# A change to a kernel

A Trainium2 kernel in raw Bass. Each change is traced through the code before it is run; then its result is given, and at the end why.

## The inputs

The reference program's inputs, by name, type and shape:

~~~text
x: float32 [4, 256, 256]
ctx_1024: float32 [4, 4096, 256]
mask_Bx1xSxS2_if1: int32 [4, 1, 256, 4096]
L0_xattn_Wv: float32 [16, 16]
L0_xattn_Wk: float32 [16, 16]
L0_xattn_Wq: float32 [16, 16]
L0_xattn_Wo: float32 [256, 256]
L0_xattn_bo: float32 [256]
L0_attn_Wq: float32 [256, 256]
L0_attn_bq: float32 [256]
L0_attn_Wk: float32 [256, 256]
L0_attn_bk: float32 [256]
L0_attn_Wv: float32 [256, 256]
L0_attn_bv: float32 [256]
L0_attn_Wo: float32 [256, 256]
L0_attn_bo: float32 [256]
L0_ffn_Wg: float32 [256, 8]
L0_ffn_We: float32 [256, 256]
L0_ffn_be: float32 [256]
L1_xattn_w_q: float32 [256, 256]
L1_xattn_w_k: float32 [256, 256]
L1_xattn_w_v: float32 [256, 256]
L1_attn_norm_w: float32 [256]
L1_attn_norm_b: float32 [256]
L1_attn_fwd_in_proj_w: float32 [512, 128]
L1_attn_fwd_conv_w: float32 [256, 1, 4]
L1_attn_fwd_conv_b: float32 [256]
L1_attn_fwd_x_proj_w: float32 [40, 256]
L1_attn_fwd_dt_proj_w: float32 [256, 8]
L1_attn_fwd_dt_proj_b: float32 [256]
L1_attn_fwd_A_log: float32 [256, 16]
L1_attn_fwd_D: float32 [256]
L1_attn_fwd_out_proj_w: float32 [128, 256]
L1_attn_bwd_in_proj_w: float32 [512, 128]
L1_attn_bwd_conv_w: float32 [256, 1, 4]
L1_attn_bwd_conv_b: float32 [256]
L1_attn_bwd_x_proj_w: float32 [40, 256]
L1_attn_bwd_dt_proj_w: float32 [256, 8]
L1_attn_bwd_dt_proj_b: float32 [256]
L1_attn_bwd_A_log: float32 [256, 16]
L1_attn_bwd_D: float32 [256]
L1_attn_bwd_out_proj_w: float32 [128, 256]
L1_ffn_tile_sigs: float32 [8, 256]
L1_ffn_W: float32 [8, 256, 256]
L1_ffn_b: float32 [8, 256]
~~~

## The kernel

This version passes the check below. Parts that the changes do not touch are left out, as marked.

~~~python
import math
from contextlib import ExitStack
import concourse.bass as bass
from concourse import mybir
ALU = mybir.AluOpType
ACT = mybir.ActivationFunctionType
AX = mybir.AxisListType
F32 = mybir.dt.float32
BF16 = mybir.dt.bfloat16
I32 = mybir.dt.int32
U32 = mybir.dt.uint32
P = 128
B, S, E, SK = 4, 256, 256, 4096
H, D = 16, 16
# ... lines 15 to 56 left out
LEAD = 3
FIRST_P = -(H + LEAD)
CROSS_PER = 4
# ... lines 60 to 80 left out
MASK_PIECE = 1024
MASK_PIECES = B * S * SK // (P * MASK_PIECE) // B
SMALLEST, LARGEST = 1.0e-12, 1.0e12
def cross_it(p, slot):
    m = CROSS_PER * (p - FIRST_P) + slot
# ... lines 86 to 96 left out
def due_before(name, p, slot):
    return due(name, p, slot - 1) if slot else due(name, p - 1, CROSS_PER - 1)
def ctx_unit(p, slot, first=0):
    for b in range(B):
        i = CROSS_PER * (p - CTX_P[b]) + slot - first
# ... lines 102 to 112 left out
def attention(nc, a, X, ps, ident, tops, rows, out):
    ctx, sb, sem = scope(nc, "attn")
    with ctx:
# ... lines 116 to 126 left out
        mstage = [region(8 + i).bitcast(I32) for i in range(2)]
# ... lines 128 to 169 left out
        mjunk = cut(early, 5248, 512).bitcast(BF16)
        mzero = sb("mzero", [P, B, MASK_PIECES])
# ... lines 172 to 279 left out
        mask_loaded, mask_checked = [sem(f"mask_loaded{i}") for i in range(2)], sem("mask_checked")
# ... lines 281 to 298 left out
        gen = {n: sem(f"gen_{n}") for n in ("scores", "copied", "taken", "shifted", "exp", "value_placed", "pv", "acc", "turned", "turn", "heads", "step")}
# ... lines 300 to 313 left out
        def _(pe):
# ... lines 315 to 354 left out
            def general_batch(b, m):
# ... lines 356 to 372 left out
                for g in range(GROUPS):
# ... lines 374 to 379 left out
                    if g:
                        pe.wait_ge(s_["turn"], g)
# ... lines 382 to 391 left out
                pe.wait_ge(s_["turn"], GROUPS)
# ... lines 393 to 663 left out
            for p in range(FIRST_P, LAST_P):
                done = p - 1
                for slot in range(CROSS_PER):
# ... lines 667 to 671 left out
                    elif cross_it(p, slot - 1) == CROSS_ITS - 1 or (slot == 0 and cross_it(p - 1, CROSS_PER - 1) == CROSS_ITS - 1):
# ... lines 673 to 701 left out
                    if slot == 3:
                        n = (p - FIRST_P) // CROSS_PER - 1
                        if (p - FIRST_P) % CROSS_PER == 0 and 0 <= n < B * GROUPS and n % GROUPS < GROUPS - 1:
# ... lines 705 to 771 left out
                    for b in range(B):
                        n = CROSS_PER * (p - SSM_P[b] - 12) + slot - 1
                        if 0 <= n < EX:
                            ffn_products(b, n)
        @block.sync
        def _(sp):
            x = a["x"].rearrange("b (t p) d -> b p t d", p=P)
            def load_group(n):
                b, g = n // GROUPS, n % GROUPS
                if n >= 2:
                    sp.wait_ge(scores_made, 2 * PAIRS_OF_KT * (n - 1))
                else:
                    sp.wait_ge(kx_zeroed, n + 1)
                for j in range(HG):
                    r = g % 2 * 64 + j * D
                    sp.dma_start(kx[n % 2][32 * j:32 * j + D, :], a["ctxT"][b * C + g // 2, r:r + D, :]).then_inc(k_loaded[n % 2], 16)
                if n:
                    sp.wait_ge(values_ready, n)
                sp.dma_start(region(2), a["ctxV"][n]).then_inc(v_loaded, 16)
            def load_mask(i):
                b, piece = i // MASK_PIECES, i % MASK_PIECES
                if i >= 2:
                    sp.wait_ge(mask_checked, i - 1)
                part = a["maskT"][b].rearrange("k q -> (k q)").rearrange("(p n) -> p n", p=P)
                sp.dma_start(mstage[i % 2], part[:, piece * MASK_PIECE:(piece + 1) * MASK_PIECE]).then_inc(mask_loaded[i % 2], 16)
            sp.dma_start(X[:, 0:T, :], x[0]).then_inc(x_loaded[0], 16)
            sp.dma_start(w16[:, 0, :], a["wq0"]).then_inc(fold_loaded, 16)
            sp.dma_start(w16[:, 1, :], a["wk0"]).then_inc(fold_loaded, 16)
            for b in range(1, B):
                sp.dma_start(X[:, b * T:(b + 1) * T, :], x[b]).then_inc(x_loaded[b], 16)
            load_group(0)
            sp.dma_start(wo0[:], a["wo0T"].rearrange("(c p) n -> p c n", p=P)).then_inc(wo_loaded, 16)
            sp.dma_start(bo0[:], a["bo0"].partition_broadcast(P)).then_inc(wo_loaded, 16)
            sp.wait_ge(fold_copied, 1)
            sp.wait_ge(zeroed, 2)
            for gc in range(2):
                for j in range(HG):
                    r = 64 * gc + D * j
                    sp.dma_start(Mpad[r:r + D, gc, 32 * j:32 * j + D], m16[:]).then_inc(m_placed, 16)
            for h in range(P // D):
                sp.dma_start(Vbd[h * D:(h + 1) * D, h * D:(h + 1) * D], a["wv0"]).then_inc(v_placed, 16)
            sp.wait_ge(w_zeroed, 4)
            for w, name in ((wq, "wq1T"), (wk, "wk1T")):
                for c in range(C):
                    sp.dma_start(w[:, c, :, :, 0:D].rearrange("p g j d -> p (g j) d"),
                                 a[name][c * P:(c + 1) * P, :].rearrange("p (h d) -> p h d", d=D)).then_inc(w_loaded, 16)
            for w, name in ((bv, "bv1"), (bo, "bo1")):
                sp.dma_start(w[:], a[name].partition_broadcast(P)).then_inc(w_loaded, 16)
            for w, name in ((wv, "wv1T"), (wo, "wo1T")):
                sp.dma_start(w[:], a[name].rearrange("(c p) n -> p c n", p=P)).then_inc(w_loaded, 16)
            for w, name in ((bq, "bq1"), (bk, "bk1")):
                for j in range(HG):
                    sp.dma_start(w[32 * j:32 * j + D, :], a[name][j]).then_inc(w_loaded, 16)
            for w, name in ((wq2, "wq2"), (wk2, "wk2"), (wv2, "wv2T")):
                sp.dma_start(w[:], a[name].rearrange("(c p) n -> p c n", p=P)).then_inc(ctx_w_loaded, 16)
            sp.dma_start(wg[:], a["wg"].rearrange("(c p) n -> p c n", p=P)).then_inc(moe_loaded, 16)
            sp.dma_start(we[:], a["we"].rearrange("(c p) n -> p c n", p=P)).then_inc(moe_loaded, 16)
            sp.dma_start(be[:], a["be"].partition_broadcast(P)).then_inc(moe_loaded, 16)
            for i in range(2):
                load_mask(i)
# ... lines 832 to 838 stand in the diff
                b, m = n // CTX_CHUNKS, n % CTX_CHUNKS
                if n >= CHUNKS_HELD:
                    sp.wait_ge(c_scores, T * (n - CHUNKS_HELD + 1))
                for c in range(C):
                    sp.dma_start(ck[n % CHUNKS_HELD][:, c, :], a["ctxT"][b * C + c, :, m * 512:(m + 1) * 512]).then_inc(ck_loaded[n % CHUNKS_HELD], 16)
            def load_values(n):
                b, w = n // CTX_CHUNKS, n % CTX_CHUNKS
                if n >= CHUNKS_HELD:
                    sp.wait_ge(c_pv, T * (n - CHUNKS_HELD + 1))
                sp.dma_start(cv[n % CHUNKS_HELD], a["ctx"][b, w * 512:(w + 1) * 512, :].rearrange("(k p) d -> p k d", p=P)).then_inc(cv_loaded[n % CHUNKS_HELD], 16)
            def load_states(i, half):
                n = i * N_HALF + half
                if half == 0:
                    sp.wait_ge(rows_stored, 16 * (i + 1))
                if n >= BC_HELD:
                    sp.wait_ge(hc_ready, n - BC_HELD + 1)
                elif n == 0:
                    sp.wait_ge(s_made, B * H)
                elif n == 2:
                    sp.wait_ge(pm_ready, B * H)
                part = rows[i].rearrange("(j n) s -> j (n s)", j=2)[:, 2 * half * S:(2 * half + 2) * S]
                sp.dma_start(bc[n % BC_HELD].rearrange("p j n s -> p j (n s)"), part.partition_broadcast(P)).then_inc(bc_loaded[n % BC_HELD], 16)
            sp.wait_ge(scores_made, 2 * PAIRS_OF_KT * (B * GROUPS - 1))
            for n in range(CHUNKS_HELD):
                load_keys(n)
            sp.wait_ge(misc_taken, misc["heads", B - 1] + 1)
            sp.wait_ge(pv_done, CROSS_ITS)
            for w, name in ((win, "win"), (wx, "wx"), (wout, "wout"), (alog, "alog"), (cw, "cw"), (cb, "cb"), (bdt, "bdt"), (dcol, "dcol")):
                sp.dma_start(w, a[name]).then_inc(ssm_loaded, 16)
            for w, name in ((nw, "nw"), (nb, "nb")):
                sp.dma_start(w, a[name].partition_broadcast(P)).then_inc(ssm_loaded, 16)
            sp.dma_start(wdt[32:32 + RANK], a["wdt"]).then_inc(ssm_loaded, 16)
            for n in range(CHUNKS_HELD):
                load_values(n)
            sp.dma_start(sig, a["sigT"].rearrange("(c p) n -> p c n", p=P)).then_inc(ffn_loaded, 16)
            sp.dma_start(fbias[0:EX, :], a["bias3"]).then_inc(ffn_loaded, 16)
            for c in range(C):
                sp.dma_start(w3[:, c], a["w3"][:, c * P:(c + 1) * P, :].rearrange("x p n -> p x n")).then_inc(ffn_loaded, 16)
            for p in range(CTX_P[0], LAST_P):
                for slot in range(CROSS_PER):
                    for b in range(B):
                        i = CROSS_PER * (p - CTX_P[b]) + slot - T
                        if i % T == 0 and 0 <= i < CTX_UNITS and b * CTX_CHUNKS + i // T + CHUNKS_HELD < B * CTX_CHUNKS:
                            load_keys(b * CTX_CHUNKS + i // T + CHUNKS_HELD)
                        i -= CTX_TURN + 1
                        if i % T == 0 and 0 <= i < CTX_UNITS and b * CTX_CHUNKS + i // T + CHUNKS_HELD < B * CTX_CHUNKS:
                            load_values(b * CTX_CHUNKS + i // T + CHUNKS_HELD)
                    if slot == 3:
                        for i in passes(-3, p):
                            sp.wait_ge(misc_taken, misc["xd", i] + 1)
                            sp.dma_start(rows[i], xd[0:2 * N_STATE, i % 2, :]).then_inc(rows_stored, 16)
                    if slot >= 2:
                        for i, half in halves(-2, p, slot % 2):
                            load_states(i, half)
                    if slot == 0:
                        for b in batches(15, p):
                            sp.wait_ge(y_used, EX * (b + 1))
                            sp.dma_start(out[b].rearrange("(t p) d -> p t d", p=P), X[:, b * T:(b + 1) * T, :]).then_inc(stored, 16)
            sp.wait_ge(stored, 16 * B)
        @block.gpsimd
        def _(pool):
# ... lines 900 to 908 left out
            def find_bad(b):
                pool.wait_ge(mask_checked, MASK_PIECES * (b + 1))
                step(pool.tensor_tensor(mfold[:, 0:4], mzero[:, b, 0:4], mzero[:, b, 4:8], ALU.add))
                step(pool.tensor_tensor(mfold[:, 0:2], mfold[:, 0:2], mfold[:, 2:4], ALU.add))
                step(pool.tensor_tensor(mfold[:, 4:5], mfold[:, 0:1], mfold[:, 1:2], ALU.add))
# ... lines 914 to 916 left out
                pool.tensor_scalar(bad[:], mfold[:, 6:7], -1.0, 1.0, ALU.mult, ALU.add).then_inc(bad_ready, 1)
            def general_batch(b):
# ... lines 919 to 931 left out
                def masked(it, steps):
                    n = it * 8 + steps
                    pool.tensor_scalar(gneg[:], gm[:], 0.0, None, ALU.is_equal).then_inc(s_["step"], 1)
                    pool.wait_ge(s_["step"], n + 1)
                    pool.sem_inc(passed, 1)
                    pool.tensor_scalar(gkeep[:], gneg[:], -1.0, 1.0, ALU.mult, ALU.add).then_inc(s_["step"], 1)
# ... lines 938 to 944 left out
                    pool.tensor_tensor(gs[:], gs[:], neg4, ALU.add).then_inc(s_["step"], 1)
                    pool.wait_ge(s_["step"], n + 5)
                    pool.sem_inc(passed, 1)
                for g in range(GROUPS):
# ... lines 949 to 983 left out
                    pool.wait_ge(s_["turn"], g + 1)
# ... lines 985 to 996 left out
            def keep_top(p):
# ... lines 998 to 1001 left out
                pool.tensor_scalar(pm[:], work[:, i], LOW, None, ALU.is_equal).then_inc(sel_ready, 1)
# ... lines 1003 to 1037 left out
            pool.tensor_tensor(X[:], X[:], bo0[:].unsqueeze(1).to_broadcast([P, ROWS, E]), ALU.add).then_inc(bo0_added, 1)
            roots = [B]
            for p in range(FIRST_P, LAST_P):
# ... lines 1041 to 1051 left out
                n = (p - FIRST_P) // CROSS_PER + 1
                if (p - FIRST_P) % CROSS_PER == 1 and n < B * GROUPS:
                    place_values(n)
                if ending and d == 2:
                    root(roots[0])
                    roots[0] += 1
                    pool.wait_ge(xn_ready, h + 1)
                    pool.tensor_tensor(X[:, h * T:(h + 1) * T], X[:, h * T:(h + 1) * T], bo[:].unsqueeze(1).to_broadcast([P, T, E]), ALU.add).then_inc(bo_added, 1)
                for b in due_after("out", p):
                    root(roots[0])
                    roots[0] += 1
                for b in due_after("logits", p):
                    if b < B - 1:
                        pool.wait_ge(oh_ready, b + 1)
                        total = ohsum[:, b + 1, :]
                        step(pool.tensor_tensor(total, oh[:, T * b, :], oh[:, T * b + 1, :], ALU.add))
                        if b:
                            step(pool.tensor_tensor(total, total, ohsum[:, b, :], ALU.add))
                        pool.sem_inc(ohsum_ready, 1)
                for b in due_after("place", p):
                    root(roots[0])
                    roots[0] += 1
                if p == CTX_P[0] + 3:
                    for i in range(2):
                        pool.memset(decay[i], 0.0).then_inc(ssm_zeroed, 1)
                    step(pool.memset(mirror, 0.0))
                    pool.affine_select(out=mirror, in_=mirror, compare_op=ALU.not_equal, fill=1.0, base=1 - P,
                                       pattern=[[1, P]], channel_multiplier=1).then_inc(ssm_consts, 1)
                    pool.wait_ge(ffn_loaded, FFN_LOADS)
                    step(pool.tensor_scalar(below, sig, 0.0, None, ALU.is_lt))
                    step(pool.tensor_scalar(sig, sig, 0.0, None, ALU.is_gt))
                    pool.tensor_tensor(sig, sig, below, ALU.subtract).then_inc(ssm_consts, 1)
                for b in batches(-6, p):
                    root(roots[0])
                    root(roots[0] + 1)
                    roots[0] += 2
                    pool.wait_ge(xs_ready, b + 1)
                    pool.wait_ge(ssm_loaded, SSM_LOADS)
                    step(pool.tensor_tensor(xs, xs, nw.unsqueeze(1).to_broadcast([P, T, E]), ALU.mult))
                    pool.tensor_tensor(xs, xs, nb.unsqueeze(1).to_broadcast([P, T, E]), ALU.add).then_inc(xs2_ready, 1)
                if p == SSM_P[0] - 4:
                    pool.wait_ge(misc_taken, misc["qk", B - 1, GROUPS - 1] + 1)
                    for i in range(2):
                        pool.memset(xcp[i][:, :, 0:TAPS - 1], 0.0).then_inc(ssm_zeroed, 1)
                for b in batches(9, p):
                    root(roots[0])
                    roots[0] += 1
        @block.scalar
        def _(act):
            def cross_exp(m):
                if m >= 2:
                    act.wait_ge(pv_done, m - 1)
                for i in range(2):
                    act.wait_ge(scores_made, 2 * m + i + 1)
                    first = unit_bank(2 * m + i)
                    act.activation(probs[m % 2][:, 2 * i:2 * i + 2], ps[:, first:first + 2, :], ACT.Exp, scale=1.0 / 16.0).then_inc(exp_done, 1)
            def copy_acc(n):
                b, g = n // GROUPS, n % GROUPS
                act.wait_ge(pv_done, PAIRS_OF_KT * (n + 1))
# ... lines 1111 to 1119 stand in the diff
            def take_qk(b, g):
                act.wait_ge(misc_made, misc["qk", b, g] + 1)
                act.activation(qT[:, g, :], M_[:, 0:S], ACT.Identity, bias=bq[:, g:g + 1])
                act.activation(kT[:, g, :], M_[:, S:2 * S], ACT.Identity, bias=bk[:, g:g + 1]).then_inc(misc_taken, 1)
            def take_scores(p):
                act.wait_ge(s_made, p + 1)
                if p >= 2:
                    act.wait_ge(picked, PICKS * (p - 2) + 4)
                act.copy(s[:, p % 2].rearrange("p t k -> p (t k)"), S_).then_inc(s_copied, 1)
            def soft(p):
                i = p % 2
                act.wait_ge(picked, PICKS * p + 2)
                act.mul(nmax[:], top[:, :, 0, 0], -0.25).then_inc(nmax_ready, 1)
                act.wait_ge(nmax_ready, p + 1)
                if p >= 2:
                    act.wait_ge(pm_ready, p - 1)
                for t in range(T):
                    act.activation(e[:, i, t], s[:, i, t], ACT.Exp, scale=0.25, bias=nmax[:, t:t + 1]).then_inc(e_ready, 1)
                act.wait_ge(e_ready, T * (p + 1))
            def take_pT(p):
                act.wait_ge(pm_turned, p + 1)
                if p:
                    act.wait_ge(misc_made, misc["sums", p - 1] + 1)
                act.copy(pT[:].rearrange("p t k q -> p (t k q)"), T_).then_inc(pT_ready, 1)
            def take_sums(p):
                b, g, j = where(p)
                if j == 0 and p:
                    act.wait_ge(ao_ready, GROUPS * b + g)
                take_misc(sums[:, :, j, :], M_[:, 0:T * VP].rearrange("p (t v) -> p t v", t=T), "sums", p)
            def general_batch(b):
                s_ = {**gen, **gen_dma[b]}
                def copy(it):
                    act.wait_ge(s_["scores"], it + 1)
                    act.copy(gs[:], slots[:, :, 0:S]).then_inc(s_["copied"], 1)
                def exp(nth):
                    act.wait_ge(s_["shifted"], nth + 1)
                    act.activation(gs[:], gs[:], ACT.Exp, scale=1.0 / 16.0).then_inc(s_["exp"], 1)
                for g in range(GROUPS):
                    first = 2 * g * KT
                    if g == 0:
                        copy(0)
                    with act.Fori(0 if g else 1, KT) as k:
                        act.wait_ge(s_["taken"], k + g * KT)
                        copy(k + first)
                    act.wait_ge(s_["taken"], (g + 1) * KT)
                    if g == 0:
                        copy(KT)
                        exp(0)
                    with act.Fori(0 if g else 1, KT) as k:
                        act.wait_ge(s_["pv"], k + g * KT)
                        copy(k + (first + KT))
                        exp(k + g * KT)
                    act.wait_ge(s_["pv"], (g + 1) * KT)
                    act.copy(gacc[:], M_[:, 0:S]).then_inc(s_["acc"], 1)
                    act.wait_ge(s_["turned"], g + 1)
                    if g:
                        act.wait_ge(s_["heads"], g)
                    act.copy(gturn[:].rearrange("p t j v -> p (t j v)"), M_[:, 0:S]).then_inc(s_["turn"], 1)
# ... lines 1178 to 1185 left out
            def ctx_exp(b, m):
                if m == 0:
                    act.wait_ge(c_nmax, b + 1)
                for t in range(T):
                    part = sc[:, t, m * 1024:(m + 1) * 1024]
                    act.activation(part, part, ACT.Exp, scale=1.0 / 16.0, bias=cmax[:, t:t + 1], accum_out=cden[:, t, m:m + 1]).then_inc(c_exp, 1)
# ... lines 1192 to 1197 left out
            def soften(i):
# ... lines 1199 to 1202 left out
                for k in range(C):
                    ins = act.activation(xcp[d][:, k, TAPS - 1:], xcs[d][:, k, :], ACT.Identity, scale=dcol[:, d, k:k + 1])
# ... lines 1205 to 1210 left out
                act.copy(xd[0:40, d, :], M_[0:40, 0:S]).then_inc(misc_taken, 1)
            def make_log(i):
                d = i % 2
                act.wait_ge(misc_made, misc["dt", i] + 1)
                act.activation(cvv[d][:, 0, :], M_[:, 0:S], ACT.Identity, bias=bdt[:, d, 0:1]).then_inc(act_step, 1)
                act.activation(cvv[d][:, 1, :], M_[:, S:2 * S], ACT.Identity, bias=bdt[:, d, 1:2]).then_inc(misc_taken, 1)
                act.wait_ge(act_step, 3 * i + 1)
                act.wait_ge(misc_taken, misc["dt", i] + 1)
                act.activation(dt[d], cvv[d], ACT.Abs).then_inc(act_step, 1)
                act.wait_ge(act_step, 3 * i + 2)
                act.activation(dt[d], dt[d], ACT.Exp, scale=-1.0).then_inc(act_step, 1)
                act.wait_ge(act_step, 3 * i + 3)
                act.activation(dt[d], dt[d], ACT.Ln, bias=1.0).then_inc(l_ready, 1)
            def decays(i, half):
                n, d = i * N_HALF + half, i % 2
                if half == 0:
                    act.wait_ge(dt_ready, i + 1)
                if n == 0:
                    act.wait_ge(ssm_zeroed, 4)
                    act.wait_ge(a_ready, 1)
                if n >= 2:
                    act.wait_ge(scanned, n - 1)
                for j in range(2):
                    for k in range(C):
                        state = 2 * half + j
                        ins = act.activation(decay[n % 2][:, j, k, 1:S], dt[d][:, k, 1:S], ACT.Exp, scale=A[:, d, k, state:state + 1])
                ins.then_inc(decay_ready, 1)
            def gates(b):
                act.wait_ge(lmax_ready, b + 1)
                for t in range(T):
                    act.activation(ex[:, t], lg[:, t], ACT.Exp, bias=lmax[:, t:t + 1], accum_out=den[:, t:t + 1]).then_inc(den_ready, 1)
            flat_c = lambda tile: tile.rearrange("p c s -> p (c s)")
            for b in range(B):
                act.wait_ge(xall_turned, b + 1)
                act.copy(xnT_all[:, :, b * S:(b + 1) * S], ps[:, b % 2, :].rearrange("p (c s) -> p c s", c=C)).then_inc(xall_copied, 1)
            for w in range(2):
                for g in range(GROUPS):
                    act.wait_ge(q_made, w * GROUPS + g + 1)
                    act.copy(qpad[:, g, w * 512:(w + 1) * 512], ps[:, 2 + g, :]).then_inc(q_copied, 1)
            act.wait_ge(fold_made, 3)
            act.copy(G[:].rearrange("p c n -> p (c n)"), ps[:, 7, :]).then_inc(g_copied, 1)
            for p in range(FIRST_P, LAST_P):
                done = p - 1
                h, d = (p + LEAD) // H, (p + LEAD) % H
                ending = 0 <= h < B and p + LEAD >= 0
                for slot in range(CROSS_PER):
                    m = cross_it(p, slot)
                    unit = ctx_unit(p, slot, 1)
                    if unit is not None:
                        ctx_copy(*unit)
                    unit = ctx_unit(p, slot, CTX_TURN + 1)
                    if unit is not None:
                        ctx_pT(*unit)
                    for b in range(B):
                        n = CROSS_PER * (p - CTX_P[b]) + slot - CTX_UNITS - 1
                        if 0 <= n < CTX_CHUNKS // 2:
                            ctx_exp(b, n)
                    if m is not None:
# ... lines 1269 to 1276 stand in the diff
                        if 0 <= p < B * H:
                            soft(p)
                        b, q = p // H, p % H
                        if 0 <= p < B * H and q in (3, 7, 11):
                            take_qk(b, (q + 1) // 4)
                        if ending and d == 1:
                            act.wait_ge(misc_taken, misc["bad", h] + 1)
                            way = act.value_load(general[0:1, h:h + 1])
                            with act.If(way > 0):
                                general_batch(h)
                    if slot == 1:
                        if 0 <= done < B * H:
                            take_pT(done)
                        if ending and d == 1:
                            take_misc(headsT.rearrange("p c s -> p (c s)"), M_, "heads", h)
                        if ending and d == 2:
                            take_misc(xnT.rearrange("p c s -> p (c s)"), M_, "xn", h)
                    if slot == 2:
                        if 0 <= p + 1 < B * H and (p + 1) % H:
                            take_scores(p + 1)
                        if ending and d == 2:
                            take_sums(done) if done >= 0 else None
                            take_qk(h, 0)
                    if slot == 3:
                        if ending and d == 0:
                            take_sums(done) if done >= 0 else None
                            take_misc(general[:, h:h + 1], M_[:, 0:1], "bad", h)
                        elif ending and d == 2:
                            take_scores(p + 1)
                        elif 0 <= done < B * H:
                            take_sums(done)
                    taken = lambda name: due_before(name, p, slot)
                    for b in taken("ao"):
                        take_misc(flat_c(aoT), M_, "ao", b)
                    for b in taken("xm"):
                        take_misc(flat_c(xmT), M_, "xm", b)
                    for b in taken("xc"):
                        take_misc(flat_c(xcT), M_, "xc", b)
                    for b in taken("q"):
                        take_misc(q2[:, b % 2].rearrange("p c s -> p (c s)"), M_, "q", b)
                    for b in taken("o"):
                        take_misc(flat_c(oT), M_, "o", b)
                    if slot == 0:
                        if p == SSM_P[0] - 6:
                            act.wait_ge(ssm_loaded, SSM_LOADS)
                            act.activation(A, alog, ACT.Exp).then_inc(a_exp, 1)
                        for i in passes(-4, p):
                            take_misc(xcp[i % 2][:, :, TAPS - 1:], M_.rearrange("p (c s) -> p c s", c=C), "xc", "ssm", i)
                        for i in passes(-2, p):
                            make_log(i)
                        for i, half in halves(0, p, 1):
                            decays(i, half)
                    if slot == 3:
                        for b in batches(10, p):
                            take_misc(flat_c(xmT), M_, "fx", b)
                        for b in batches(11, p):
                            take_misc(ohT[0:EX, :], M_[0:EX, 0:T * P], "fo", b)
                    if slot == 2:
                        for b in due_after("logits", p):
                            gates(b)
                        for b in batches(-5, p):
                            take_misc(flat_c(xT), M_, "xs", b)
                        for i in passes(-4, p):
                            act.wait_ge(misc_made, misc["z", "ssm", i] + 1)
                            if i == 2:
                                act.wait_ge(misc_made, misc["out", B - 1] + 1)
                            if i >= 3:
                                act.wait_ge(gated, i - 2)
                            act.activation(sz[i % 3], M_.rearrange("p (c s) -> p c s", c=C), ACT.Silu).then_inc(misc_taken, 1)
                        for i in passes(-3, p):
                            take_xd(i)
                        for i, half in halves(-1, p, 0):
                            decays(i, half)
                    if slot == 3:
                        for i in passes(-4, p):
                            soften(i)
        @block.vector
        def _(dve):
            count = [0]
            def step(ins):
                count[0] += 1
                ins.then_inc(dve_step, 1)
                dve.wait_ge(dve_step, count[0])
            def normalise(k, x, out):
                for t in range(T):
                    step(dve.bn_stats(stats[:, t], x[:, t]))
                    step(dve.bn_aggr(mv[:, t], stats[:, t]))
                dve.tensor_scalar(ve[:], mv[:, :, 1], EPS, None, ALU.add).then_inc(var_ready, 1)
# ... lines 1365 to 1370 stand in the diff
                step(dve.reciprocal(recip[:, :, g * HG:(g + 1) * HG], turned[:, :, :, D]))
                dve.tensor_tensor(heads[:, :, g * HG * D:(g + 1) * HG * D].rearrange("p t (j d) -> p t j d", d=D), turned[:, :, :, 0:D],
                                  recip[:, :, g * HG:(g + 1) * HG].unsqueeze(3).to_broadcast([P, T, HG, D]), ALU.mult).then_inc(misc_taken, 1)
            def check(b):
                r = recip[:].rearrange("p t h -> p (t h)")
                step(dve.tensor_scalar(chk[:], r, SMALLEST, None, ALU.is_ge))
                step(dve.scalar_tensor_tensor(out=chk[:], in0=r, scalar=LARGEST, in1=chk[:], op0=ALU.is_le, op1=ALU.mult))
                dve.tensor_reduce(least[:], chk[:], AX.X, ALU.min).then_inc(checked, 1)
            def add(b, name):
                x = X[:, b * T:(b + 1) * T].rearrange("p t e -> p (t e)")
                dve.wait_ge(misc_made, misc[name, b] + 1)
                dve.tensor_tensor(x, x, M_, ALU.add).then_inc(misc_taken, 1)
                dve.wait_ge(misc_taken, misc[name, b] + 1)
            def add_v(b):
                dve.wait_ge(misc_made, misc["v", b] + 1)
                dve.tensor_tensor(v[:, b % 2 * T:(b % 2 + 1) * T, :, 0:D], M_.rearrange("p (t h d) -> p t h d", t=T, d=D),
                                  bv[:].rearrange("p (h d) -> p h d", d=D).unsqueeze(1).to_broadcast([P, T, H, D]), ALU.add).then_inc(misc_taken, 1)
            def divide_self(p):
                b, g, j = where(p)
                dve.wait_ge(misc_taken, misc["sums", p] + 1)
                step(dve.reciprocal(srecip[:], sums[:, :, :, D]))
                dve.tensor_tensor(ao[:, :, g * HG * D:(g + 1) * HG * D].rearrange("p t (j d) -> p t j d", d=D), sums[:, :, :, 0:D],
                                  srecip[:].unsqueeze(3).to_broadcast([P, T, HG, D]), ALU.mult).then_inc(ao_ready, 1)
            def choose(b):
                dve.wait_ge(misc_made, misc["logits", b] + 1)
                dve.tensor_copy(lg[:].rearrange("p t e -> p (t e)"), M_[:, 0:T * EX]).then_inc(misc_taken, 1)
                dve.wait_ge(misc_taken, misc["logits", b] + 1)
                for t in range(T):
                    step(dve.max(best[:, t], lg[:, t]))
                for t in range(T):
                    step(dve.max_index(idx[:, t], best[:, t], lg[:, t]))
                step(dve.tensor_copy(idxf[:], idx[:, :, 0]))
                step(dve.tensor_scalar(oh[:, T * b], expert[:], idxf[:, 0:1], None, ALU.is_equal))
                dve.tensor_scalar(oh[:, T * b + 1], expert[:], idxf[:, 1:2], None, ALU.is_equal).then_inc(oh_ready, 1)
                dve.tensor_scalar(lmax[:], best[:, :, 0], -1.0, None, ALU.mult).then_inc(lmax_ready, 1)
            def add_bias(b):
                dve.wait_ge(misc_made, misc["h", b] + 1)
                dve.tensor_tensor(hb[:], M_.rearrange("p (t e) -> p t e", t=T), be[:].unsqueeze(1).to_broadcast([P, T, E]), ALU.add).then_inc(misc_taken, 1)
            def add_expert(b):
                dve.wait_ge(den_ready, T * (b + 1))
                step(dve.reciprocal(gate[:], den[:]))
                dve.wait_ge(misc_made, misc["place", b] + 1)
                dve.tensor_tensor(place[:], M_[:, 0:T * EX].rearrange("p (t e) -> p t e", t=T), oh[:, T * b:T * (b + 1)], ALU.mult).then_inc(misc_taken, 1)
                dve.wait_ge(misc_taken, misc["place", b] + 1)
                step(dve.reduce_sum(rank[:], place[:], AX.X))
                step(dve.tensor_scalar(keep[:], rank[:], float(CAP), None, ALU.is_le))
                step(dve.tensor_tensor(keep[:], keep[:], gate[:], ALU.mult))
                for t in range(T):
                    x = X[:, T * b + t]
                    step(dve.scalar_tensor_tensor(out=x, in0=hb[:, t], scalar=keep[:, t:t + 1], in1=x, op0=ALU.mult, op1=ALU.add))
            def ctx_max(b, t, m):
                dve.wait_ge(c_copied, b * CTX_UNITS + 2 * T * m + t + 3)
                dve.reduce_max(mx[:, t, m:m + 1], sc[:, t, m * 1024:(m + 1) * 1024], AX.X).then_inc(c_max, 1)
            def ctx_top(b):
                dve.wait_ge(c_max, (b + 1) * CTX_CHUNKS)
                step(dve.tensor_reduce(cmax[:], mx[:], AX.X, ALU.max))
                dve.tensor_scalar(cmax[:], cmax[:], -1.0 / 16.0, None, ALU.mult).then_inc(c_nmax, 1)
            def ctx_divide(b):
                dve.wait_ge(c_exp, (b + 1) * CTX_CHUNKS)
                step(dve.tensor_reduce(crecip[:], cden[:], AX.X, ALU.add))
# ... lines 1431 to 1434 left out
            def ssm_norms(b):
# ... lines 1436 to 1438 left out
                dve.tensor_tensor(x, x, xs, ALU.add).then_inc(dve_step, 1)
# ... lines 1440 to 1442 left out
            def convolve(i):
# ... lines 1444 to 1446 left out
                for k in range(C):
                    tap = lambda n: xcp[d][:, k, n:n + S]
                    step(dve.tensor_scalar(cvv[d][:, k, :], tap(TAPS - 1), cw[:, d, k, TAPS - 1:TAPS], cb[:, d, k:k + 1], ALU.mult, ALU.add))
                    for n in range(TAPS - 1):
                        ins = dve.scalar_tensor_tensor(out=cvv[d][:, k, :], in0=tap(n), scalar=cw[:, d, k, n:n + 1], in1=cvv[d][:, k, :], op0=ALU.mult, op1=ALU.add)
# ... lines 1452 to 1454 left out
            def add_log(i):
                d = i % 2
                dve.wait_ge(l_ready, i + 1)
                dve.scalar_tensor_tensor(out=dt[d], in0=cvv[d], scalar=0.0, in1=dt[d], op0=ALU.max, op1=ALU.add).then_inc(dt_ready, 1)
                dve.wait_ge(dt_ready, i + 1)
                step(dve.tensor_tensor(du[d], dt[d], xcs[d], ALU.mult))
            def half_states(i, half):
# ... lines 1462 to 1473 left out
                dve.tensor_tensor_scan(flat(hc[n % HC_HELD]), flat(decay[n % 2]), flat(hc[n % HC_HELD]), 0.0, ALU.mult, ALU.add).then_inc(scanned, 1)
# ... lines 1475 to 1481 left out
                dve.tensor_tensor(part, y_of(i).rearrange("p (c s) -> p c s", c=C), sz[i % 3], ALU.mult).then_inc(gated, 1)
            def choose_tile(b):
                dve.wait_ge(misc_made, misc["fl", b] + 1)
                dve.tensor_copy(lg[:].rearrange("p t e -> p (t e)"), M_[:, 0:T * EX]).then_inc(misc_taken, 1)
                dve.wait_ge(misc_taken, misc["fl", b] + 1)
                for t in range(T):
                    step(dve.max(best[:, t], lg[:, t]))
                for t in range(T):
                    step(dve.max_index(idx[:, t], best[:, t], lg[:, t]))
                step(dve.tensor_copy(idxf[:], idx[:, :, 0]))
                step(dve.tensor_scalar(foh[:, 0], expert[:], idxf[:, 0:1], None, ALU.is_equal))
                dve.tensor_scalar(foh[:, 1], expert[:], idxf[:, 1:2], None, ALU.is_equal).then_inc(foh_ready, 1)
                dve.wait_ge(foh_ready, b + 1)
            def ffn_start(b):
                x = X[:, b * T:(b + 1) * T].rearrange("p t e -> p (t e)")
                dve.wait_ge(misc_made, misc["fb", b] + 1)
                dve.tensor_tensor(yb.rearrange("p t e -> p (t e)"), x, M_, ALU.add).then_inc(misc_taken, 1)
                dve.wait_ge(misc_taken, misc["fb", b] + 1)
            def ffn_add(b, n):
                t, pair, unit = n // (EX // 2), n % (EX // 2), b * EX + n
                dve.wait_ge(y_made, unit + 1)
                y = yb[:, t]
                step(dve.scalar_tensor_tensor(out=y, in0=y_pair(unit)[:, 0], scalar=foh[:, t, 2 * pair:2 * pair + 1], in1=y, op0=ALU.mult, op1=ALU.add))
                out_y = X[:, b * T + t] if pair == EX // 2 - 1 else y
                dve.scalar_tensor_tensor(out=out_y, in0=y_pair(unit)[:, 1], scalar=foh[:, t, 2 * pair + 1:2 * pair + 2], in1=y, op0=ALU.mult, op1=ALU.add).then_inc(y_used, 1)
                dve.wait_ge(y_used, unit + 1)
            def between(p, turn):
                h, d = (p + LEAD) // H, (p + LEAD) % H
                ending = 0 <= h < B and p + LEAD >= 0
                if turn == 1:
                    for i in passes(5, p):
                        gate_pass(i)
                    n = (p - 1 - FIRST_P) // CROSS_PER - 1
                    if (p - 1 - FIRST_P) % CROSS_PER == 0 and 0 <= n < B * GROUPS and n % GROUPS < GROUPS - 1:
                        divide(n // GROUPS, n % GROUPS)
                    if p - 1 >= 0 and (p - 1) // H < B and (p - 1) % H == 0:
                        add_v((p - 1) // H)
                    if 0 <= p - 2 < B * H and (p - 2) % HG == HG - 1:
                        divide_self(p - 2)
                    for b in due_after("out", p):
                        dve.wait_ge(bo_added, b + 1)
                        add(b, "out")
                        normalise(norms[0], X[:, b * T:(b + 1) * T], xm).then_inc(xm_ready, 1)
                        norms[0] += 1
                    for b in due_after("logits", p):
                        choose(b)
                    for b in due_after("h", p):
                        add_bias(b)
                    for b in due_after("place", p):
                        add_expert(b)
                        normalise(norms[0], X[:, b * T:(b + 1) * T], xc).then_inc(xc_ready, 1)
                        norms[0] += 1
                    for b in due_after("octx", p):
                        add(b, "octx")
                    if p == SSM_P[0] - 5:
                        dve.wait_ge(a_exp, 1)
                        dve.tensor_scalar(A, A, -1.0, None, ALU.mult).then_inc(a_ready, 1)
                    for b in batches(-6, p):
# ... lines 1540 to 1545 stand in the diff
                            ctx_max(b, turn // 2, p - CTX_P[b] - 1)
                for b in range(B):
                    if turn == 0 and p == CTX_P[b] + 4:
                        ctx_max(b, 0, 3)
                        ctx_max(b, 1, 3)
                        ctx_top(b)
                    if turn == 6 and p == CTX_P[b] + 8:
                        ctx_divide(b)
                    n = 4 * (p - SSM_P[b] - 12) + turn // 2 - 2
                    if turn % 2 == 1 and 0 <= n < EX:
                        ffn_add(b, n)
                if turn == 2:
                    for i, half in halves(0, p, 0):
                        half_states(i, half)
                if turn == 3:
                    for b in batches(11, p):
                        choose_tile(b)
                    for b in batches(12, p):
                        ffn_start(b)
                if turn == 4:
                    for i in passes(-4, p):
                        convolve(i)
                if turn == 5:
                    for i, half in halves(0, p, 1):
                        half_states(i, half)
                if turn == 6:
                    for b in batches(9, p):
                        add(b, "sout")
                        normalise(norms[0], X[:, b * T:(b + 1) * T], xm).then_inc(fx_ready, 1)
                        norms[0] += 1
                if turn == 5 and ending and d == 0:
                    divide(h, GROUPS - 1)
                    dve.wait_ge(misc_taken, misc["acc", h, GROUPS - 1] + 1)
                    check(h)
                if turn == 0 and ending and d == 2:
                    if h == 0:
                        dve.wait_ge(bo0_added, 1)
                    add(h, "projected")
                    normalise(norms[0], X[:, h * T:(h + 1) * T], xn).then_inc(xn_ready, 1)
                    norms[0] += 1
            def select(p):
                i = p % 2
                base = PICKS * p
                dve.wait_ge(s_copied, p + 1)
                if p:
                    dve.wait_ge(e_ready, T * p)
                if p >= 2:
                    dve.wait_ge(pm_ready, p - 1)
                for turn in range(TOPK // 8):
                    between(p, turn)
                    n = base + 4 * turn
                    for t in range(T):
                        if turn:
                            dve.wait_ge(picked, n - T + t + 1)
                        dve.max(top[:, t, turn], s[:, i, t] if turn == 0 else work[:, i, t]).then_inc(picked, 1)
                    for t in range(T):
                        dve.wait_ge(picked, n + t + 1)
                        dve.match_replace(work[:, i, t], top[:, t, turn], s[:, i, t] if turn == 0 else work[:, i, t], LOW).then_inc(picked, 1)
# ... lines 1604 to 1613 left out
            for p in range(FIRST_P, LAST_P):
                if 0 <= p < B * H:
                    select(p)
                else:
                    for turn in range(TOPK // 8):
                        between(p, turn)
# ... lines 1620 to 1670 left out
~~~

## The check

Each version is built for the chip and then run in the instruction-level simulator with its race detector on. The run must end, and the outputs must be finite and agree with the reference within bounds. A version can fail by a data race, a semaphore race, a deadlock, NaN or inf, wrong values, a read of memory that it has not written, or a refusal by the build. The simulator fills memory that was never written with NaN and refuses most reads of bytes that still belong to an earlier tile.

## Change 1, to the kernel above

~~~diff
--- before.py
+++ after.py
@@ -832,7 +832,7 @@
             for n in range(B * GROUPS):
                 if n + 1 < B * GROUPS:
                     load_group(n + 1)
-                for i in range(2 * n + 2, 2 * n + 4):
+                for i in range(CROSS_PER * n + 2, CROSS_PER * n + CROSS_PER + 2):
                     if i < B * MASK_PIECES:
                         load_mask(i)
             def load_keys(n):
@@ -1111,9 +1111,6 @@
                 if b:
                     act.wait_ge(misc_made, misc["acc", b - 1, g] + 1)
                 act.copy(accT[:, g, :], acc).then_inc(acc_copied, 1)
-            def check_mask(i):
-                act.wait_ge(mask_loaded[i % 2], 16 * (i // 2 + 1))
-                act.activation(mjunk[:], mstage[i % 2], ACT.Exp, scale=-100.0, accum_out=mzero[:, i // MASK_PIECES, i % MASK_PIECES:i % MASK_PIECES + 1]).then_inc(mask_checked, 1)
             def take_misc(out, part, *name):
                 act.wait_ge(misc_made, misc[name] + 1)
                 act.copy(out, part).then_inc(misc_taken, 1)
@@ -1269,8 +1266,6 @@
                         cross_exp(m)
                         if m % PAIRS_OF_KT == 0 and m:
                             copy_acc(m // PAIRS_OF_KT - 1)
-                        if m % 8 == 4:
-                            check_mask(m // 8)
                     elif cross_it(p, slot - 1) == CROSS_ITS - 1 or (slot == 0 and cross_it(p - 1, CROSS_PER - 1) == CROSS_ITS - 1):
                         copy_acc(B * GROUPS - 1)
                     if slot == 0:
@@ -1365,6 +1360,9 @@
                 dve.wait_ge(rstd_ready, k + 1)
                 step(dve.tensor_scalar(out[:, 0], x[:, 0], mv[:, 0, 0:1], rstd[:, 0:1], ALU.subtract, ALU.mult))
                 return dve.tensor_scalar(out[:, 1], x[:, 1], mv[:, 1, 0:1], rstd[:, 1:2], ALU.subtract, ALU.mult)
+            def check_mask(i):
+                dve.wait_ge(mask_loaded[i % 2], 16 * (i // 2 + 1))
+                dve.tensor_scalar(mjunk[:], mstage[i % 2], 0.0, 0.0, ALU.is_equal, ALU.add, accum_out=mzero[:, i // MASK_PIECES, i % MASK_PIECES:i % MASK_PIECES + 1]).then_inc(mask_checked, 1)
             def divide(b, g):
                 dve.wait_ge(misc_made, misc["acc", b, g] + 1)
                 turned = M_[:, 0:S].rearrange("p (t j v) -> p t j v", t=T, j=HG)
@@ -1540,6 +1538,8 @@
                         ssm_norms(b)
                     for i in passes(-1, p):
                         add_log(i)
+                if turn == 2 and 0 <= p - FIRST_P - 1 < B * MASK_PIECES:
+                    check_mask(p - FIRST_P - 1)
                 if turn in (1, 3):
                     for b in range(B):
                         if 0 < p - CTX_P[b] < CTX_CHUNKS // 2:
~~~

### Trace

1. Hunks in order.
 - SP: per group n, the mask loads become pieces 4n+2..4n+5 instead of 2n+2 and 2n+3 (`mstage`, `mask_loaded`, `mask_checked`).
 - ACT: `check_mask` is removed.
 - ACT: its call at `m % 8 == 4` is removed.
 - DVE: a new `check_mask` uses `tensor_scalar` with `accum_out` (`mjunk`, `mzero`).
 - DVE: it is called in `between` at turn 2, for piece p - FIRST_P - 1.

2. Coverage. MASK_PIECES = 4·256·4096/(128·1024)//4 = 8, so there are 32 pieces. FIRST_P = -19. Piece 0 is checked at p = -18, piece 15 at p = -3, piece 31 at p = 13. Loads: 0 and 1 come first; n=0 gives 2..5, n=1 gives 6..9, n=7 gives 30 and 31 with 32 and 33 cut by `if i < B * MASK_PIECES`. Each piece is loaded once and checked once, in order.

3. Can a stage buffer be overwritten while it is read? `load_mask(i)` waits `mask_checked` ≥ i-1, so pieces 0..i-2 are finished, and i-2 is the last user of `mstage[i % 2]`. Piece 2 needs 1, piece 17 needs 16, piece 31 needs 30. On the other side, `dve.wait_ge(mask_loaded[i % 2], 16 * (i // 2 + 1))` asks 16 for pieces 0 and 1, 144 for 16 and 17, 256 for 30 and 31. The two parities have separate semaphores and never two loads in flight on one, which meets the Trainium skill's DMA rule (DMA: Bandwidth & Descriptors) that only the full 16 means landed.

4. Does the faster pace make a wait cycle? In trip n-1 SP issues piece 4n+1, which needs check 4n-1, at DVE p = -19+4n. Then comes `load_group(n+1)`, for cross iterations 16(n+1) onward, by `cross_it` at p = -19+4n+4. So the group load waits on a DVE turn about four pairs earlier. For n=4: check 15 at p = -3, group 5 used from p = 1. For n=1: check 3 at p = -15, group 2 from p = -11. After n=7 no mask wait remains.

5. The reverse edge: piece 4n+2, checked at p = -19+4n+3, sits behind `load_group(n+1)`, which waits `scores_made` ≥ 32n, groups 0..n-1, whose pairs end at p = -19+4n-1. For n=7, piece 30 is checked at p = 12 and needs scores finished by about p = 8. `values_ready` ≥ n+1 comes from `place_values(n)` in Pool's pass p = -19+4(n-1)+1, earlier too. The edges run back to earlier p, so no cycle closes among the printed waits.

6. Does removing the ACT block drop an ordering others used? It carried only the wait on `mask_loaded`. `find_bad(b)` still waits `mask_checked` ≥ 8(b+1); the increments now come from DVE alone, so no second engine can satisfy it. For b=0 the eighth check falls at p = -11, ahead of the ending at p = -3; for b=3 at p = 13.

7. Operands. Input int32 [128,1024] in SBUF, output `mjunk` 512 words viewed as 1024 bf16, accumulator one column of `mzero`. The Trainium skill's PSUM page names `tensor_scalar` with an accumulator output, and the engine converts integers to fp32. Zero gives 1, anything else 0, and the `ALU.add` accumulation counts zeros, at most 1024, exact in fp32. The old Exp with scale -100 gave the same count for a 0/1 mask. The dtype default of `sb` is not printed. Each piece has its own column i // 8, i % 8.

8. Consecutive writes of `mjunk`: from p = -18 to -15 little stands between checks, and check i+1 waits a load that follows check i-1 only. Does this race? Both writers are on DVE, whose queue is strict FIFO and whose next operation starts only after the pipe empties (PSUM page's FIFO statement, VectorE DRAIN section); nothing printed reads `mjunk`. The stale-read warning concerns read-after-write, which is absent here.

9. Could another engine touch `mjunk` or `mstage` at once, now that ACT is not the writer? Overlaps inside `early` and `region` are left out. The last use moves from p = 44 (m = 252) to p = 13, so later reuse is further away; the first use stays near p = -18 and follows the same loads.

10. Weighing: no printed line yields a certain fault. The riskiest access is the DVE read of `mstage[i % 2]`, closed by the `mask_loaded` wait and `mask_checked` ≥ i-1. Remaining doubt lies in the unordered `mjunk` rewrites and hidden overlaps, a possible data race. The forecast is a pass.

Verdict before the run: it passes the check (chance of passing: 75 in 100).

### Result

The version failed with a data race.

~~~text
RaceCondition: Single-core race (core 0)
WRITE(attn_early) without proper synchronization with prior op WRITE(attn_early) which is DVE instruction #32, but this WRITE is only synchronized with DVE instructions through #30.
Prior Instruction I-17958 : DVE TensorScalarPtr wait:S[attn_mask_loaded0]>=16 out=[dt.bfloat16@attn_early_set+10496:[[17664, 128], [1, 1024]], dt.float32@attn_mzero_set:[[32, 128], [1, 1]]] in=[dt.int32@attn_arena_set+23744:[[25792, 128], [1, 1024]], 0, 0] op0=AluOpType.is_equal reverse0=False op1=AluOpType.add reverse1=False apply_transpose=False is_tensor_scalar_addr=False is_scalar_tensor_tensor=False is_tensor_tensor_scan=False negate_second_output=False  update:S[attn_mask_checked]++1
Current Instruction I-17960 : DVE TensorScalarPtr wait:S[attn_mask_loaded1]>=16 out=[dt.bfloat16@attn_early_set+10496:[[17664, 128], [1, 1024]], dt.float32@attn_mzero_set+1:[[32, 128], [1, 1]]] in=[dt.int32@attn_arena_set+24768:[[25792, 128], [1, 1024]], 0, 0] op0=AluOpType.is_equal reverse0=False op1=AluOpType.add reverse1=False apply_transpose=False is_tensor_scalar_addr=False is_scalar_tensor_tensor=False is_tensor_tensor_scan=False negate_second_output=False  update:S[attn_mask_checked]++1
~~~

## Trying a fix

The prior write is the `mjunk` output of `check_mask(0)`, DVE #32 (I-17958, `mask_loaded0`>=16, mzero+0). The current write is `check_mask(1)` (I-17960, `mask_loaded1`>=16, mzero+1), to the same 1024 bf16 at `attn_early_set`+10496. It is ordered only after DVE work through #30. Piece 1 was loaded before any check, so its load carries no word of check 0; later, `load_mask(i)` waits `mask_checked` >= i-1, never the i that includes check i-1. Step 8 saw both gaps but took queue order for completion. The added `dve.tensor_scalar(mjunk[:], ...` line set this off. A repair must make check i wait for count i. Putting the wait in `check_mask` covers all 32 pieces; a wait in `load_mask` would miss piece 1, already loaded.

~~~diff
--- before.py
+++ after.py
@@ -1362,4 +1362,6 @@
                 return dve.tensor_scalar(out[:, 1], x[:, 1], mv[:, 1, 0:1], rstd[:, 1:2], ALU.subtract, ALU.mult)
             def check_mask(i):
+                if i:
+                    dve.wait_ge(mask_checked, i)
                 dve.wait_ge(mask_loaded[i % 2], 16 * (i // 2 + 1))
                 dve.tensor_scalar(mjunk[:], mstage[i % 2], 0.0, 0.0, ALU.is_equal, ALU.add, accum_out=mzero[:, i // MASK_PIECES, i % MASK_PIECES:i % MASK_PIECES + 1]).then_inc(mask_checked, 1)
~~~

Check i now starts after `mask_checked` reaches i, so every earlier write of `mjunk` has landed. The count comes only from earlier DVE instructions, hence no cycle, and increment i+1 is ordered after the wait. SP and Pool waits on `mask_checked` keep their counts. The remaining risk is a second overlap in the left-out layout of `early` or the arena, or the general path, now that DVE owns the accesses. That risk looks moderate to small. Chance of passing: 85 in 100.

The patched version passed the check.

The pass confirms that the added wait orders the `mjunk` writes and that the check finds no second fault behind it; the patched version was not run on a chip. It cures the fault and gives up only the possible overlap of successive checks. "a wait in `load_mask` would miss piece 1, already loaded" holds only under the printed `if i >= 2:`: `load_mask(1)` could itself wait for check 0. "A repair must make check i wait for count i" is too strict as well: the load of piece i already follows check i-2, so two scratch buffers used in turn would also order the writes, if there is room for them.

## Why change 1 failed

The rule comes from the message: two DVE writes of the same bytes need a chain of waits, or an explicit drain, that orders the second after the first has completed, and queue order does not count. In the passing kernel the checks were eight iterations apart on ACT, with `cross_exp` between them waiting `pv_done`, likely a chain back through `exp_done`; the PE lines that would close it are left out.

On a chip likely nothing is harmed (not run): no printed line reads `mjunk`, and the counts go to separate `mzero` columns.

The trace in hindsight. Step 8 found the exact pair and closed it wrongly: "Both writers are on DVE, whose queue is strict FIFO and whose next operation starts only after the pipe empties". The Trainium skill's VectorE page calls the DRAIN a start-to-start gap, not a data-visibility fence, and adds that an operation that is not held starts earlier. Limiting the concern to read-after-write was the second assumption.

The code showed the need: `step` follows each DVE operation given to it with `dve.wait_ge(dve_step, count[0])`, while the new `check_mask` had no such wait until the patched version.

Step 6 listed only `mask_loaded` as lost. It missed the intervening `cross_exp` waits that separated successive checks on ACT. Step 10 named the `mjunk` rewrites as remaining doubt, yet ranked the `mstage` read as riskiest. The counts in steps 2 to 5 stand.

To carry over. When repeated writes of one SBUF scratch buffer move to another compute engine, find the wait or explicit drain that orders each write after the previous one there; queue order does not satisfy this checker, even if nothing reads the scratch.
